# A change to a kernel

A Trainium2 kernel in raw Bass. Each change is traced through the code before it is run; then its result is given, and at the end why.

## The inputs

From the reference program:

~~~python
kernel_name = 'mk_metaformer_d1_conv_nhwc512_r4_fe1062'
_drawn_inputs = setup_inputs
def setup_inputs(seed: int=0):
    np.random.seed(seed)
    _w = jnp.asarray
    def _rec_inputs():
        import jax
        import jax.numpy as jnp
        _gk = jax.random.key(seed)
        x = -0.000125 + 0.9999 * jax.random.normal(jax.random.fold_in(_gk, 1), (16, 16, 16, 128), jnp.float32)
        return x
    x = _rec_inputs()
    def _L0_conv_setup():
        import jax, jax.numpy as jnp
        import numpy as np
        B, H, W, C = (16, 16, 16, 128)
        DIM, VDIM = (64, 64)
        key = jax.random.key(seed)
        ks = jax.random.split(key, 5)
        s = 0.02
        return {'x': jax.random.normal(ks[0], (B, H, W, C), jnp.float32), 'Wq': jax.random.normal(ks[1], (C, DIM), jnp.float32) * s, 'bq': jnp.zeros((DIM,), jnp.float32), 'Wk': jax.random.normal(ks[2], (C, VDIM), jnp.float32) * s, 'bk': jnp.zeros((VDIM,), jnp.float32), 'Wv': jax.random.normal(ks[3], (C, VDIM), jnp.float32) * s, 'bv': jnp.zeros((VDIM,), jnp.float32), 'Wr': jax.random.normal(ks[4], (DIM, C), jnp.float32) * s, 'br': jnp.zeros((C,), jnp.float32)}
    _L0_conv_all = _L0_conv_setup()
    _L0_conv_in = {k: v for k, v in _L0_conv_all.items() if k in ('Wq', 'bq', 'Wk', 'bk', 'Wv', 'bv', 'Wr', 'br')}
    del _L0_conv_all
    def _L0_ffn_setup():
        import jax, jax.numpy as jnp
        import numpy as np
        NUM_EXPERTS = 8
        TOP_K = 2
        key = jax.random.key(seed)
        ks = jax.random.split(key, 6)
        B, S, D, F, E = (2, 512, 128, 384, NUM_EXPERTS)
        scale = 0.02
        return {'x': jax.random.normal(ks[0], (B, S, D), dtype=jnp.float32), 'Wg': jax.random.normal(ks[1], (D, E), dtype=jnp.float32) * scale, 'W1': jax.random.normal(ks[2], (E, D, F), dtype=jnp.float32) * scale, 'W2': jax.random.normal(ks[3], (E, F, D), dtype=jnp.float32) * scale, 'W3': jax.random.normal(ks[4], (E, D, F), dtype=jnp.float32) * scale, 'b3': jax.random.normal(ks[5], (E, F), dtype=jnp.float32) * scale}
    _L0_ffn_all = _L0_ffn_setup()
    _L0_ffn_in = {k: v for k, v in _L0_ffn_all.items() if k in ('Wg', 'W1', 'W2', 'W3', 'b3')}
    del _L0_ffn_all
    return {'x': x, 'L0_conv_Wq': _L0_conv_in['Wq'], 'L0_conv_bq': _L0_conv_in['bq'], 'L0_conv_Wk': _L0_conv_in['Wk'], 'L0_conv_bk': _L0_conv_in['bk'], 'L0_conv_Wv': _L0_conv_in['Wv'], 'L0_conv_bv': _L0_conv_in['bv'], 'L0_conv_Wr': _L0_conv_in['Wr'], 'L0_conv_br': _L0_conv_in['br'], 'L0_ffn_Wg': _L0_ffn_in['Wg'], 'L0_ffn_W1': _L0_ffn_in['W1'], 'L0_ffn_W2': _L0_ffn_in['W2'], 'L0_ffn_W3': _L0_ffn_in['W3'], 'L0_ffn_b3': _L0_ffn_in['b3']}
def setup_inputs(seed=0):
    import zlib
    import numpy as np
    out = dict(_drawn_inputs(seed))
    spreads = {'L0_conv_bq': (0.0, 0.8),
     'L0_conv_bk': (0.0, 0.8),
     'L0_conv_bv': (0.0, 0.8),
     'L0_conv_br': (0.0, 0.1)}
    factors = {'L0_conv_Wq': 8.0,
     'L0_conv_Wk': 8.0,
     'L0_conv_Wv': 8.0,
     'L0_conv_Wr': 8.0,
     'L0_ffn_Wg': 8.0,
     'L0_ffn_W1': 7.884,
     'L0_ffn_W2': 7.832,
     'L0_ffn_W3': 7.863,
     'L0_ffn_b3': 8.0}
    for name, (base, spread) in spreads.items():
        noise = np.random.default_rng([zlib.crc32(name.encode()), seed]).standard_normal(out[name].shape)
        drawn = base * np.exp(spread * noise) if base else spread * noise
        out[name] = jnp.asarray(drawn.astype(out[name].dtype))
    for name, factor in factors.items():
        out[name] = (out[name] * factor).astype(out[name].dtype)
    return out
~~~

## The kernel

This version passes the check below. Parts that the changes do not touch are left out, as marked.

~~~python
from contextlib import ExitStack
import concourse.bass as bass
from concourse import mybir
F32 = mybir.dt.float32
F32R = mybir.dt.float32r
BF16 = mybir.dt.bfloat16
I32 = mybir.dt.int32
U32 = mybir.dt.uint32
ALU = mybir.AluOpType
ACT = mybir.ActivationFunctionType
AX = mybir.AxisListType
P = 128
LN_C_EPS = 1e-6
LN_T_EPS = 1e-5
def ds(start, size):
    return slice(start, start + size) if isinstance(start, int) else bass.ds(start, size)
class Step:
    def __init__(self, pair, offset):
        self.pair, self.offset = pair, offset
        self.par = offset % 2
        self.half = pair + offset // 2
        self.n = pair * 2 + offset
    def shift(self, k):
        return Step(self.pair, self.offset + k)
class Slot:
    def __init__(self, rnd, offset, ring, tiles):
        self.rnd, self.offset, self.size, self.tiles = rnd, offset, ring, tiles
        self.n = rnd * ring + offset
        self.par = offset % 2
        self.ring = offset % ring
        self.round = rnd + offset // ring
    def shift(self, k):
        return Slot(self.rnd, self.offset + k, self.size, self.tiles)
    def has(self, k):
        return not isinstance(self.n, int) or 0 <= self.n + k < self.tiles
def build(nc, x, Wq, bq, Wk, bk, Wv, bv, Wr, br, Wg, W1, W2, W3, b3, out):
    B, H, W, C = x.shape
    TOK = B * H * W
    NT = TOK // P
    DIM = Wq.shape[1]
    VDIM = Wk.shape[1]
    E, _, F = W1.shape
    TPU = 4
    NU = NT // TPU
    IMG = H * W
    K = 2
    KF = F // P
    REGION = TOK + P
    NS = (K * TOK + E * (P - 1)) // P
    SPARE = NS - K * TOK // P
    LOOPED = NU - 4
    ROW = P + 2
    RING = 8
    LAST_RING = 4
    DEST, WEIGHT = P, P + 1
# ... lines 56 to 61 left out
    with ExitStack() as ctx:
        def sb(name, shape, dt=F32):
            return ctx.enter_context(nc.sbuf_tensor(name, shape, dt))
        def sem(name):
            return ctx.enter_context(nc.semaphore(name))
        bank = [ctx.enter_context(nc.psum_tensor(f"bank{i}", [P, 512], F32)) for i in range(8)]
        ident = sb("ident", [P, P])
        earlier = sb("earlier", [P, P], BF16)
        all_ones = sb("all_ones", [P, P], BF16)
# ... lines 71 to 85 left out
        wq_t = sb("wq_t", [DIM, C])
        wqr = sb("wqr", [P, C])
        bq_wide = sb("bq_wide", [DIM, P])
        bqr = sb("bqr", [P, C])
        wg = sb("wg", [P, E])
# ... lines 91 to 97 stand in the diff
        mean_var = sb("mean_var", [P, 2, TPU, 2])
        var_eps = sb("var_eps", [P, 2, TPU])
        power = sb("power", [P, 2, TPU])
        rstd = sb("rstd", [P, 2, TPU])
        shift = sb("shift", [P, 2, TPU])
# ... lines 103 to 120 left out
        member = sb("member", [P, TPU, E], BF16)
# ... lines 122 to 127 left out
        place = sb("place", [P, TPU, E])
# ... lines 129 to 144 left out
        ring_upi = sb("ring_upi", [1, RING], I32)
        before_last = sb("before_last", [1, RING], I32)
        ring_tiles = sb("ring_tiles", [1, RING], I32)
        first_half = sb("first_half", [1, RING], I32)
        xs = [sb(f"xs{i}", [P, ROW]) for i in range(RING)]
# ... lines 150 to 156 stand in the diff
        w_flat = w_all[:].rearrange("p e j f -> p (e j f)")
        UC = TPU * C
# ... lines 159 to 165 stand in the diff
        small_in = sem("small_in")
        b3_in = sem("b3_in")
# ... lines 168 to 173 stand in the diff
        wqr_sb = sem("wqr_sb")
        x_in = [sem(f"x_in{i}") for i in range(2)]
        rstd_ready = sem("rstd_ready")
        shift_ready = sem("shift_ready")
# ... lines 178 to 216 left out
        waited_pool = sem("waited_pool")
# ... lines 218 to 220 left out
        table_ready = sem("table_ready")
# ... lines 222 to 224 left out
        xs_in = [sem(f"xs_in{i}") for i in range(RING)]
        xst_ps = sem("xst_ps")
        xs_hi_ready = sem("xs_hi_ready")
        xs_lo_ready = sem("xs_lo_ready")
# ... lines 229 to 248 stand in the diff
        def at_least(eng, semaphore, value):
            if not (isinstance(value, int) and value <= 0):
                eng.wait_ge(semaphore, value)
        def wait_in_front(eng, own, *waits):
            for semaphore, value in waits:
                eng.wait_ge(semaphore, value)
            eng.sem_inc(own, 1)
        def exists(u):
            return not isinstance(u.n, int) or 0 <= u.n < NU
        def mean_var_read(n):
            return [] if isinstance(n, int) and n <= 0 else [(rstd_ready, n), (shift_ready, n)]
        def wait_norms(eng, m):
            if exists(m.shift(-1)):
                eng.wait_ge(xn_ready, m.n)
            else:
                at_least(eng, tn_ready, m.n - 3)
        def run_units(eng, iteration, first=2):
            for i in range(-2, first):
                iteration(Step(0, i))
            with eng.Fori(1, 1 + LOOPED // 2) as q:
                iteration(Step(q, first - 2))
# ... lines 270 to 276 stand in the diff
            for o in range(RING):
                step(Slot(0, o, RING, NS))
# ... lines 279 to 285 stand in the diff
            ahead = min(RING, NS - s.n) if isinstance(s.n, int) else RING
            _, values = nc.values_load_multi_w_load_instructions(
                slot_expert[0:1, ds(s.n - back, back + ahead)], engines=(engine,), min_val=0, max_val=E - 1,
                skip_runtime_bounds_check_because="VectorE clamps slot_expert to 0 .. E-1 when it writes it")
            for i, value in enumerate(values):
                experts[s.offset - back + i] = value
        @block.sync
        def _(sp):
            def load_x(u):
                at_least(sp, x_in[u.par], u.half * 16)
                sp.dma_start(x_all[:, ds(u.n * TPU, TPU), :].rearrange("p (b s) c -> p b (s c)", s=2),
                             x_tok[:, ds(u.n * 2, 2), :]).then_inc(x_in[u.par], 16)
            load_x(Step(0, 0))
            for dst, src in ((wkv[:, 0:VDIM], Wk), (wkv[:, VDIM:P], Wv),
                             (bkv[0:VDIM, :], bk.unsqueeze(1)), (bkv[VDIM:P, :], bv.unsqueeze(1))):
# ... lines 301 to 306 stand in the diff
                sp.dma_start(w_all[:, :, 2, k * C:(k + 1) * C],
                             W2[:, k * P:(k + 1) * P, :].rearrange("e p d -> p e d")).then_inc(expert_in, 16)
# ... lines 309 to 316 stand in the diff
                sp.dma_start(sorted_rows[first:first + P, :], pad_rows[:, E + i, :]).then_inc(pads_in, 16)
            def free_rows(u):
                sp.wait_ge(scattered[u.par], u.half * (16 * SCATTERS) + 16 * SCATTERS)
                sp.sem_inc(rows_free, 1)
            sp.sem_inc(rows_free, 2)
# ... lines 322 to 324 left out
            sp.wait_ge(count_ready, 1)
            for e in range(E):
                n_rows = sp.value_load(count_i[0:1, e:e + 1], min_val=0, max_val=TOK)
                sp.dma_start(sorted_rows[ds(n_rows + e * REGION, P), :], pad_rows[:, e, :]).then_inc(pads_in, 16)
            sp.wait_ge(table_ready, 1)
            def load_rows(q, b):
# ... lines 331 to 333 left out
                if isinstance(s, int) and s == 0:
                    sp.wait_ge(pads_in, 16 * (E + SPARE))
                    for i in range(2):
                        sp.wait_ge(scattered[i], 16 * SCATTERS * (NU // 2))
                sp.dma_start(xs[b][:], sorted_rows[ds(first, P), :]).then_inc(xs_in[b], 16)
# ... lines 339 to 365 left out
        def _(pe):
# ... lines 367 to 373 left out
            def transpose_xn(u):
                pe.wait_ge(xn_ready, u.n + 1)
                at_least(pe, xnt_sb, u.n)
                for t in range(TPU):
                    last = nc.tensor.transpose(bank[0][:, t * P:(t + 1) * P], xn[u.par][:, t, :], ident[:])
# ... lines 379 to 383 left out
            def transpose_probs(u):
                wait_in_front(pe, waited_pe, (probs_ready, u.n + 1), *([(pk_sb, u.n)] if exists(u.shift(-1)) else []))
                for t in range(TPU):
                    last = nc.tensor.transpose(bank[2][:, t * VDIM:(t + 1) * VDIM],
# ... lines 388 to 390 left out
            def weigh_tokens(u):
                pe.wait_ge(pk_sb, u.n + 1)
                at_least(pe, mix_sb, u.n)
                for m in range(2):
                    for s in range(2):
                        last = nc.tensor.matmul(bank[3][:, m * VDIM:(m + 1) * VDIM], xn[u.par][:, 2 * m + s, :],
                                                pk[:, 2 * m + s, :], start=(s == 0), stop=(s == 1))
                last.then_inc(xk_ps, 1)
            def mix_channels(u):
                pe.wait_ge(xk_sb, u.n + 1)
                at_least(pe, wqr_sb, 2)
                for m in range(2):
                    last = nc.tensor.matmul(bank[3][VDIM:P, P + m * C:P + (m + 1) * C],
                                            xk[:, m * VDIM:(m + 1) * VDIM], wqr[:], start=True, stop=True)
                last.then_inc(mix_ps, 1)
            def attend(u):
                pe.wait_ge(mix_sb, u.n + 1)
                at_least(pe, x1_ready, u.n)
                for t in range(TPU):
                    m, s = t // 2, t % 2
                    o = bank[4][:, t * C:(t + 1) * C]
                    last = nc.tensor.matmul(o, probs[u.par][VDIM:P, m, s * P:(s + 1) * P],
                                            mix[VDIM:P, m * C:(m + 1) * C], start=True, stop=True)
                last.then_inc(attn_ps, 1)
            def transpose_tn(u):
                pe.wait_ge(tn_ready, u.n + 1)
                at_least(pe, tnt_sb, u.n)
                for t in range(TPU):
                    last = nc.tensor.transpose(bank[5][:, t * P:(t + 1) * P], row_buf[u.par][:, t, 0, 0:C], ident[:])
                last.then_inc(tnt_ps, 1)
            def route(u):
                pe.wait_ge(tnt_sb, u.n + 1)
                at_least(pe, rows_ready, u.n)
                for t in range(TPU):
                    last = nc.tensor.matmul(bank[6][:, t * E:(t + 1) * E], tn_t[:, t * P:(t + 1) * P], wg[:],
                                            start=True, stop=True)
# ... lines 427 to 436 stand in the diff
                    last = nc.tensor.matmul(o[:, (t + 1) * E:TPU * E].rearrange("p (t e) -> p t e", e=E), all_ones[:],
# ... lines 438 to 475 stand in the diff
            pe.wait_ge(pool_consts, POOL_CONSTS)
            pe.wait_ge(kv_in, 16 * 4)
            run_units(pe, iteration)
            rank(Step(0, NU - 1))
            pe.wait_ge(rows_ready, NU)
# ... lines 481 to 487 stand in the diff
                nc.tensor.transpose(bank[0][:, 0:P], xs[s.ring][:, 0:P], ident[:]).then_inc(xst_ps, 1)
            def up(s, e):
                if not s.has(1):
                    pe.wait_ge(xs_lo_ready, s.n + 1)
                for j in range(2):
# ... lines 493 to 496 left out
                    nc.tensor.matmul(o, xs_hi[s.par][:], w[1], start=False, stop=True).then_inc((h_ps, g_ps)[j], 1)
            def transpose_act(s):
                pe.wait_ge(act_ready, s.n + 1)
                for k in range(KF):
                    last = nc.tensor.transpose(bank[5 + s.par][:, k * P:(k + 1) * P],
                                               act_rows[s.par][:, k * P:(k + 1) * P], ident[:])
                last.then_inc(actt_ps, 1)
            def down(s, e):
                pe.wait_ge(act_lo_ready, s.n + 1)
                at_least(pe, y_sb, s.n)
                for k in range(KF):
# ... lines 508 to 510 left out
                    last = nc.tensor.matmul(bank[7][:, 0:C], act_lo[s.par][:, k * P:(k + 1) * P], w[:, 0:C],
                                            start=False, stop=(k == KF - 1))
                last.then_inc(y_ps, 1)
            experts = {}
            def step(s):
# ... lines 516 to 527 left out
        def _(act):
# ... lines 529 to 537 left out
            def normalise_x(u):
                act.wait_ge(shift_ready, u.n + 1)
                at_least(act, xk_ps, u.n - 1)
                for t in range(TPU):
                    last = nc.scalar.activation(xn[u.par][:, t, :],
# ... lines 543 to 549 left out
            def exp_kv(u):
                act.wait_ge(kv_bias, u.n + 1)
                at_least(act, probs_ready, u.n)
                for m in range(2):
                    last = nc.scalar.activation(exps[:, m, :], bank[1][:, m * IMG:(m + 1) * IMG], ACT.Exp,
                                                bias=exp_bias[:, m:m + 1], accum_out=exp_sum[:, m:m + 1])
                last.then_inc(exp_done, 1)
            def copy_pk(u):
                act.wait_ge(pk_ps, u.n + 1)
                at_least(act, xk_ps, u.n)
                nc.scalar.activation(pk[:], bank[2][:, 0:TPU * VDIM].rearrange("p (t v) -> p t v", t=TPU),
                                     ACT.Copy).then_inc(pk_sb, 1)
            def copy_xk(u):
                act.wait_ge(xk_ps, u.n + 1)
                at_least(act, mix_ps, u.n)
                nc.scalar.activation(xk[:], bank[3][:, 0:P], ACT.Copy).then_inc(xk_sb, 1)
# ... lines 566 to 569 left out
            def normalise_tiles(u, tiles):
                for t in tiles:
                    last = nc.scalar.activation(
                        row_buf[u.par][:, t, :, 0:C],
                        x1_all[:, ds(u.n * TPU + t, 1), :].broadcast_to([P, K, C]),
                        ACT.Identity, bias=shift[:, 1, t:t + 1], scale=rstd[:, 1, t:t + 1])
                if TPU - 1 in tiles:
                    last.then_inc(tn_ready, 1)
            def copy_tnt(u):
# ... lines 579 to 589 stand in the diff
            def exp_gap(u):
                act.wait_ge(gap_ready, u.n + 1)
                nc.scalar.activation(gap_exp[:], gap[:], ACT.Exp).then_inc(gap_exp_ready, 1)
            def iteration(i):
                new, old = i.shift(1), i.shift(-1)
# ... lines 595 to 598 left out
                if exists(i.shift(-2)):
                    exp_gap(i.shift(-2))
                if exists(old):
                    normalise_t(old)
                if exists(i):
# ... lines 604 to 609 stand in the diff
                    copy_products()
                if exists(new):
                    exp_kv(new)
                if exists(old):
# ... lines 614 to 621 stand in the diff
            nc.scalar.activation(warm[:], gap_exp[0:1, 0:1], ACT.Silu)
            def copy_rows_t(s):
# ... lines 624 to 630 stand in the diff
                nc.scalar.activation(silu_h[s.par][:], bank[1 + s.par][:, 0:F], ACT.Silu).then_inc(silu_ready, 1)
            def copy_act_t(s):
# ... lines 633 to 644 stand in the diff
                if s.has(0):
# ... lines 646 to 654 stand in the diff
                              both[:, ds((u.n * K + 1) * UC, UC)].rearrange("p (b m) -> p b m", b=2)
                              ).then_inc(out_done, 16)
            with act.Fori(0, NU // 2) as q:
# ... lines 658 to 661 left out
        def _(dve):
# ... lines 663 to 667 left out
            nc.vector.memset(all_ones[:], 1.0).then_inc(dve_consts, 1)
            dve.wait_ge(pool_consts, POOL_CONSTS)
# ... lines 670 to 673 left out
            def after(ins, semaphore, value):
                ins.then_inc(semaphore, 1)
                dve.wait_ge(semaphore, value)
            def stats_of_x(u):
                wait_in_front(dve, waited_dve, (x_in[u.par], u.half * 16 + 16))
                for t in range(TPU):
                    last = nc.vector.bn_stats(stats[:, 0, t, :],
# ... lines 681 to 683 left out
                for t in range(TPU):
                    last = nc.vector.bn_aggr(mean_var[:, 0, t, :], stats[:, 0, t, :])
                last.then_inc(bn_c_steps, 1)
            def stats_of_x1(u):
                wait_in_front(dve, waited_dve, (x1_ready, u.n + 1))
                for t in range(TPU):
                    last = nc.vector.bn_stats(stats[:, 1, t, :],
# ... lines 691 to 693 left out
                for t in range(TPU):
                    last = nc.vector.bn_aggr(mean_var[:, 1, t, :], stats[:, 1, t, :])
# ... lines 696 to 713 left out
            def max_kv(u):
# ... lines 715 to 719 left out
                nc.vector.tensor_scalar(exp_bias[:], neg_max[:], bkv[:, 0:1], None, ALU.add).then_inc(kv_bias, 1)
            def normalise_probs(u):
# ... lines 722 to 724 left out
                for m in range(2):
                    last = nc.vector.tensor_scalar(probs[u.par][:, m, :], exps[:, m, :], inv_sum[:, m:m + 1], None, ALU.mult)
                last.then_inc(probs_ready, 1)
            def add_x(u):
                dve.wait_ge(attn_ps, u.n + 1)
                dve.wait_ge(x_br_ready, u.n + 1)
                nc.vector.tensor_tensor(x1_all[:, ds(u.n * TPU, TPU), :],
                                        bank[4][:].rearrange("p (t c) -> p t c", t=TPU),
                                        x1_all[:, ds(u.n * TPU, TPU), :], ALU.add).then_inc(x1_ready, 1)
            def choose(u):
                wait_in_front(dve, waited_dve, (logits_ps, u.n + 1))
                for t in range(TPU):
                    last = nc.vector.max(top[:, t, :], bank[6][:, t * E:(t + 1) * E])
                after(last, pick_steps, u.n * 3 + 1)
                nc.vector.tensor_tensor(gap[:], top[:, :, 1], top[:, :, 0], ALU.subtract).then_inc(gap_ready, 1)
                for t in range(TPU):
                    last = nc.vector.max_index(top_idx[:, t, :], top[:, t, :], bank[6][:, t * E:(t + 1) * E])
                after(last, pick_steps, u.n * 3 + 2)
                nc.vector.tensor_tensor(swapped[:], top_idx[:, :, 0], top_idx[:, :, 1], ALU.is_gt)
                after(nc.vector.tensor_tensor(
                    chosen[:], iota_e[:].unsqueeze(1).unsqueeze(1).broadcast_to([P, K, TPU, E]),
# ... lines 746 to 758 stand in the diff
                                        ALU.subtract).then_inc(w_lo_ready, 1)
            def weigh_and_place(u):
                rows_i = row_buf[u.par][:].bitcast(I32)
                dve.wait_ge(rows_free, u.n + 1)
                for k, way in ((0, TOK), (1, -TOK)):
                    nc.vector.scalar_tensor_tensor(
                        out=rows_i[:, :, k, DEST], in0=swapped[:], scalar=float(way),
                        in1=dest_ids[:, ds(u.n * TPU, TPU), k], op0=ALU.mult, op1=ALU.add)
                dve.wait_ge(gap_exp_ready, u.n + 1)
                after(nc.vector.tensor_scalar(gap_den[:], gap_exp[:], 1.0, None, ALU.add), weight_steps, u.n * 2 + 1)
                after(nc.vector.reciprocal(row_buf[u.par][:, :, 0, WEIGHT], gap_den[:]), weight_steps, u.n * 2 + 2)
# ... lines 770 to 776 stand in the diff
                                              place[:].unsqueeze(1).broadcast_to([P, K, TPU, E]), ALU.mult),
                      place_steps, u.n * 3 + 2)
                with nc.allow_low_precision("whole numbers below 2^24, and sums of up to four ones"):
                    nc.vector.tensor_reduce(position[u.par][:], place_of[:], AX.X, ALU.add)
                    after(nc.vector.tensor_reduce(member_sum[:], member[:].rearrange("p t e -> p e t"), AX.X, ALU.add),
                          place_steps, u.n * 3 + 3)
                nc.vector.tensor_tensor(seen[:], seen[:], member_sum[:], ALU.add).then_inc(rows_ready, 1)
            def iteration(i):
                new, old = i.shift(1), i.shift(-1)
# ... lines 786 to 796 stand in the diff
                    stats_of_x(i.shift(3))
                if exists(i):
                    add_x(i)
                    stats_of_x1(i)
                if exists(old):
                    choose(old)
                if exists(i.shift(2)):
# ... lines 804 to 809 stand in the diff
            find_shift(Step(0, 0))
            dve.wait_ge(small_in, 16 * 5)
            nc.vector.tensor_copy(bq_wide[:], bq_col[:].broadcast_to([DIM, P])).then_inc(bq_wide_ready, 1)
# ... lines 813 to 837 left out
            link(nc.vector.tensor_scalar(slot_base[:], slot_e[:], float(REGION), None, ALU.mult))
            nc.vector.scalar_tensor_tensor(out=slot_row[:], in0=slot_in[:], scalar=float(P), in1=slot_base[:],
                                           op0=ALU.mult, op1=ALU.add).then_inc(table_ready, 1)
            link(nc.vector.tensor_tensor(before_last[:], ring_up[:], run[:, E - 2:E - 1].broadcast_to([1, RING]), ALU.add))
# ... lines 842 to 883 stand in the diff
                dve.wait_ge(y_in[u.ring][k], u.round * 16 + 16)
                if k == 1:
                    dve.wait_ge(half_ready, NU)
                nc.vector.tensor_tensor(y if k == 1 else x1, x1, y, ALU.add).then_inc(done, 1)
            for k, done in ((0, half_ready), (1, res_ready)):
                with dve.Fori(0, NU // LAST_RING) as q:
                    for o in range(LAST_RING):
                        add_half(Slot(q, o, LAST_RING, NU), k, done)
        @block.gpsimd
# ... lines 893 to 901 stand in the diff
            nc.gpsimd.iota(iota_ei[:], [[1, E]], base=0, channel_multiplier=0).then_inc(pool_consts, 1)
            nc.gpsimd.iota(region_i[:], [[REGION, E]], base=0, channel_multiplier=0).then_inc(pool_consts, 1)
            nc.gpsimd.iota(dest_ids[:].rearrange("p (b s) k -> p b s k", s=2), [[2 * P, NT // 2], [1, 2], [TOK, K]],
                           base=0, channel_multiplier=2).then_inc(pool_consts, 1)
            nc.gpsimd.iota(iota_si[:], [[1, NS]], base=0, channel_multiplier=0).then_inc(pool_consts, 1)
            nc.gpsimd.iota(ring_upi[:], [[-1, RING]], base=RING - 1, channel_multiplier=0).then_inc(pool_consts, 1)
            nc.gpsimd.iota(pad_rows[:].bitcast(I32)[:, :, DEST], [[P, E + SPARE]], base=K * TOK,
                           channel_multiplier=1).then_inc(pool_consts, 1)
            def scatter_rows(u):
                wait_in_front(pool, waited_pool, (tn_ready, u.n + 1), (rows_ready, u.n + 1))
                for k in range(K):
                    for t in range(TPU):
                        c = k * TPU + t
                        nc.gpsimd.indirect_dma_start(
                            out=sorted_rows.ap(),
                            out_offset=bass.IndirectOffsetOnAxis(ap=position[u.par][:, c:c + 1], axis=0),
                            in_=row_buf[u.par][:, t, k, :], in_offset=None).then_inc(scattered[u.par], 16)
            def find_rstd(m):
# ... lines 920 to 924 left out
                nc.gpsimd.tensor_tensor(var_eps[:], mean_var[:, :, :, 1], eps[:], ALU.add).then_inc(power_steps, 1)
                pool.wait_ge(power_steps, m.n + 1)
                nc.gpsimd.tensor_tensor(rstd[:], var_eps[:], power[:], ALU.pow).then_inc(rstd_ready, 1)
            def iteration(i):
                find_rstd(i.shift(2))
                if exists(i.shift(-2)):
                    scatter_rows(i.shift(-2))
            pool.wait_ge(dve_consts, 1)
# ... lines 933 to 943 stand in the diff
                    in_=ys[s.ring][:], in_offset=None).then_inc(y_out[s.ring], 16)
            for o in range(RING):
                scatter_results(Slot(0, o, RING, NS))
            with pool.Fori(1, NS // RING) as q:
# ... lines 948 to 967 left out
~~~

## The check

Each version is built for the chip and then run in the instruction-level simulator with its race detector on. The run must end, and the outputs must be finite and agree with the reference within bounds. A version can fail by a data race, a semaphore race, a deadlock, NaN or inf, wrong values, a read of memory that it has not written, or a refusal by the build. The simulator fills memory that was never written with NaN and refuses most reads of bytes that still belong to an earlier tile.

## Change 1, to the kernel above

~~~diff
--- before.py
+++ after.py
@@ -91,7 +91,9 @@
         w_all = sb("w_all", [P, E, 3, F])
         w_up = sb("w_up", [P, E, 2, 2, F], F32R)
         w_down = sb("w_down", [P, E, KF, 2, C], F32R)
-        b3_all = sb("b3_all", [P, E, F])
+        b3_row = sb("b3_row", [1, E, F])
+        center = sb("center", [P, P])
+        ones_row = sb("ones_row", [1, P])
         x_all = sb("x_all", [P, NT, C])
         x1_all = x_all
         stats = sb("stats", [P, 2, TPU, 6])
@@ -150,7 +152,6 @@
         xs_hi = [sb(f"xs_hi{i}", [P, P], F32R) for i in range(2)]
         xs_lo = [sb(f"xs_lo{i}", [P, P], F32R) for i in range(2)]
         silu_h = [sb(f"silu_h{i}", [P, F]) for i in range(2)]
-        gate = [sb(f"gate{i}", [P, F]) for i in range(2)]
         act_rows = [sb(f"act_rows{i}", [P, F]) for i in range(2)]
         act_hi = [sb(f"act_hi{i}", [P, F], F32R) for i in range(2)]
         act_lo = [sb(f"act_lo{i}", [P, F], F32R) for i in range(2)]
@@ -159,7 +160,6 @@
         both = w_flat[:, 0:NU * K * UC]
         ys = [w_flat[:, NU * K * UC + i * P:NU * K * UC + (i + 1) * P] for i in range(RING)]
         assert NU * K * UC + RING * P <= E * 3 * F
-        y_parts = [sb(f"y_parts{i}", [P, 2, C]) for i in range(2)]
         pool_consts = sem("pool_consts")
         dve_consts = sem("dve_consts")
         kv_in = sem("kv_in")
@@ -168,6 +168,9 @@
         expert_in = sem("expert_in")
         w_hi_ready = sem("w_hi_ready")
         w_lo_ready = sem("w_lo_ready")
+        centered_ps = sem("centered_ps")
+        up_hi_ready = sem("up_hi_ready")
+        up_lo_ready = sem("up_lo_ready")
         wq_t_ps = sem("wq_t_ps")
         wq_t_sb = sem("wq_t_sb")
         wqr_ps = sem("wqr_ps")
@@ -229,20 +232,19 @@
         h_ps = sem("h_ps")
         g_ps = sem("g_ps")
         silu_ready = sem("silu_ready")
-        gate_ready = sem("gate_ready")
         act_ready = sem("act_ready")
         actt_ps = sem("actt_ps")
         act_hi_ready = sem("act_hi_ready")
         act_lo_ready = sem("act_lo_ready")
         y_ps = sem("y_ps")
         y_sb = sem("y_sb")
-        y_sum = sem("y_sum")
         y_out = [sem(f"y_out{i}") for i in range(RING)]
         y_in = [[sem(f"y_in{i}_{k}") for k in range(K)] for i in range(LAST_RING)]
         half_ready = sem("half_ready")
         res_ready = sem("res_ready")
         out_done = sem("out_done")
-        POOL_CONSTS = 8
+        POOL_CONSTS = 9
+        RANK = 2 * TPU * E
         EXPERT_LOADS = 16 * (2 + KF)
         SCATTERS = K * TPU
         block = ctx.enter_context(nc.Block())
@@ -270,7 +272,7 @@
                 iteration(Step(q, first - 1))
             for i in range(first + LOOPED, NU + 1):
                 iteration(Step(0, i))
-        def run_slots(eng, step, before=None):
+        def run_slots(eng, step, before=None, behind=2):
             if before is not None:
                 before(Slot(0, 0, RING, NS))
             rounds = (NS - 1) // RING
@@ -279,7 +281,7 @@
             with eng.Fori(1, rounds) as q:
                 for o in range(RING):
                     step(Slot(q, o, RING, NS))
-            for n in range(rounds * RING, NS + 2):
+            for n in range(rounds * RING, NS + behind):
                 step(Slot(0, n, RING, NS))
         def load_experts(s, experts, engine):
             back = 0 if isinstance(s.n, int) and s.n == 0 else 4
@@ -301,6 +303,8 @@
                 sp.dma_start(dst, src).then_inc(kv_in, 16)
             for u in range(1, 4):
                 load_x(Step(0, u))
+            sp.dma_start(b3_row[:].rearrange("p e f -> p (e f)"),
+                         b3.rearrange("e f -> (e f)").unsqueeze(0)).then_inc(b3_in, 16)
             sp.dma_start(w_all[:, :, 0, :], W1.rearrange("e c f -> c e f")).then_inc(expert_in, 16)
             sp.dma_start(w_all[:, :, 1, :], W3.rearrange("e c f -> c e f")).then_inc(expert_in, 16)
             for k in range(KF):
@@ -309,8 +313,6 @@
             with sp.Fori(2, NU // 2) as q:
                 load_x(Step(q, 0))
                 load_x(Step(q, 1))
-            sp.dma_start(b3_all[:].rearrange("p e f -> p (e f)"),
-                         b3.rearrange("e f -> (e f)").partition_broadcast(P)).then_inc(b3_in, 16)
             sp.wait_ge(pool_consts, POOL_CONSTS)
             for i in range(SPARE):
                 first = E * REGION + i * P
@@ -427,10 +429,10 @@
                 last.then_inc(logits_ps, 1)
             def rank(u):
                 pe.wait_ge(member_ready, u.n + 1)
-                o = bank[7]
-                nc.tensor.matmul(o[:, 0:TPU * E], earlier[:], member[:].rearrange("p t e -> p (t e)"),
+                o = bank[6][:, RANK:RANK + TPU * E]
+                nc.tensor.matmul(o, earlier[:], member[:].rearrange("p t e -> p (t e)"),
                                  start=True, stop=False)
-                nc.tensor.matmul(o[:, 0:TPU * E].rearrange("p (t e) -> p t e", e=E), all_ones[:],
+                nc.tensor.matmul(o.rearrange("p (t e) -> p t e", e=E), all_ones[:],
                                  seen[:].unsqueeze(1).broadcast_to([P, TPU, E]), start=False, stop=False)
                 for t in range(TPU - 1):
                     rest = TPU - 1 - t
@@ -438,38 +440,51 @@
                                             member[:, t:t + 1, :].broadcast_to([P, rest, E]),
                                             start=False, stop=(rest == 1))
                 last.then_inc(rank_ps, 1)
-            def keep_busy(free_bank, n):
+            def keep_busy(n):
                 for _ in range(n):
-                    nc.tensor.matmul(bank[free_bank][:].rearrange("p (a b) -> p a b", a=4), all_ones[:],
+                    nc.tensor.matmul(bank[0][:].rearrange("p (a b) -> p a b", a=4), all_ones[:],
                                      all_ones[:].unsqueeze(1).broadcast_to([P, 4, P]), start=True, stop=True)
+            def center_up(u, j):
+                if j == 0:
+                    at_least(pe, expert_in, EXPERT_LOADS)
+                    at_least(pe, b3_in, 16)
+                at_least(pe, up_lo_ready, u.n * 2 + j)
+                o = bank[7][:, 0:F]
+                up_w = w_all[:, ds(u.n, 1), j, :].rearrange("p a f -> p (a f)")
+                last = nc.tensor.matmul(o, center[:], up_w, start=True, stop=(j == 0))
+                if j == 1:
+                    last = nc.tensor.matmul(o, ones_row[:], b3_row[:, ds(u.n, 1), :].rearrange("p a f -> p (a f)"),
+                                            start=False, stop=True)
+                last.then_inc(centered_ps, 1)
             def iteration(i):
                 new, old = i.shift(1), i.shift(-1)
-                keep_busy(7, 3)
+                keep_busy(3)
                 if exists(new):
                     transpose_xn(new)
-                keep_busy(7, 1)
+                if exists(old):
+                    center_up(old, 0)
                 if exists(i):
                     transpose_probs(i)
-                keep_busy(7, 1)
                 if exists(i.shift(-2)):
                     rank(i.shift(-2))
-                keep_busy(6, 1)
                 if exists(new):
                     project_kv(new)
                 if isinstance(i.n, int) and i.n == -1:
                     weights_product()
-                keep_busy(6, 2)
+                keep_busy(2)
                 if exists(i):
                     weigh_tokens(i)
-                    keep_busy(6, 2)
+                    keep_busy(2)
                     mix_channels(i)
-                keep_busy(6, 3)
+                keep_busy(2)
                 if exists(old):
                     transpose_tn(old)
-                keep_busy(6, 1)
+                keep_busy(1)
                 if exists(i):
                     attend(i)
-                keep_busy(6, 3)
+                if exists(old):
+                    center_up(old, 1)
+                keep_busy(2)
                 if exists(old):
                     route(old)
             pe.wait_ge(dve_consts, 2)
@@ -481,7 +496,7 @@
             nc.tensor.matmul(bank[7][:, 0:E], all_ones[:], seen[:], start=True, stop=True).then_inc(counts_ps, 1)
             pe.wait_ge(table_ready, 1)
             pe.wait_ge(w_lo_ready, E)
-            keep_busy(7, 24)
+            keep_busy(24)
             def transpose_rows(s):
                 at_least(pe, xs_lo_ready, s.n)
                 pe.wait_ge(xs_in[s.ring], 16 * s.round + 16)
@@ -579,11 +594,12 @@
                 act.wait_ge(tnt_ps, u.n + 1)
                 at_least(act, logits_ps, u.n)
                 nc.scalar.activation(tn_t[:], bank[5][:], ACT.Copy).then_inc(tnt_sb, 1)
-            def round_weights(u):
+            def round_up_weights(u, j):
+                act.wait_ge(centered_ps, u.n * 2 + j + 1)
+                nc.scalar.activation(w_up[:, ds(u.n, 1), j, 0, :].rearrange("p a f -> p (a f)"),
+                                     bank[7][:, 0:F], ACT.Copy).then_inc(up_hi_ready, 1)
+            def round_down_weights(u):
                 act.wait_ge(expert_in, EXPERT_LOADS)
-                nc.scalar.activation(w_up[:, ds(u.n, 1), :, 0, :].rearrange("p a j f -> p (a j) f"),
-                                     w_all[:, ds(u.n, 1), 0:2, :].rearrange("p a j f -> p (a j) f"),
-                                     ACT.Copy).then_inc(w_hi_ready, 1)
                 nc.scalar.activation(w_down[:, ds(u.n, 1), :, 0, :].rearrange("p a k c -> p (a k) c"),
                                      w_all[:, ds(u.n, 1), 2, :].rearrange("p a (k c) -> p (a k) c", k=KF),
                                      ACT.Copy).then_inc(w_hi_ready, 1)
@@ -604,6 +620,8 @@
                     copy_xk(i)
                 if exists(old):
                     normalise_tiles(old, [TPU - 1])
+                if exists(old):
+                    round_up_weights(old, 0)
                 first = isinstance(i.n, int) and i.n == -1
                 if first:
                     normalise_x(i.shift(2))
@@ -614,8 +632,10 @@
                     copy_tnt(old)
                 if exists(i.shift(2)) and not first:
                     normalise_x(i.shift(2))
+                if exists(old):
+                    round_up_weights(old, 1)
                 if exists(i):
-                    round_weights(i)
+                    round_down_weights(i)
             run_units(act, iteration)
             exp_gap(Step(0, NU - 1))
             act.wait_ge(rows_ready, NU)
@@ -624,7 +644,7 @@
                 act.wait_ge(xst_ps, s.n + 1)
                 at_least(act, g_ps, s.n - 1)
                 at_least(act, xs_lo_ready, s.n - 1)
-                nc.scalar.activation(xs_hi[s.par][:], bank[0][:, 0:P], ACT.Copy).then_inc(xs_hi_ready, 1)
+                nc.scalar.activation(xs_hi[s.par][:], bank[0][:, 0:P], ACT.Copy, bias=1.0).then_inc(xs_hi_ready, 1)
             def silu(s):
                 act.wait_ge(h_ps, s.n + 1)
                 at_least(act, act_ready, s.n - 1)
@@ -633,12 +653,6 @@
                 act.wait_ge(actt_ps, s.n + 1)
                 at_least(act, y_ps, s.n - 1)
                 nc.scalar.activation(act_hi[s.par][:], bank[5 + s.par][:, 0:F], ACT.Copy).then_inc(act_hi_ready, 1)
-            def scale_result(s):
-                act.wait_ge(y_ps, s.n + 1)
-                at_least(act, y_sum, s.n - 1)
-                nc.scalar.activation(y_parts[s.par][:].rearrange("p a c -> p (a c)"),
-                                     bank[7][:, 0:2 * C], ACT.Copy,
-                                     scale=xs[s.ring][:, WEIGHT:WEIGHT + 1]).then_inc(y_sb, 1)
             def step(s):
                 if s.has(1):
                     copy_rows_t(s.shift(1))
@@ -646,9 +660,7 @@
                     silu(s)
                 if s.has(-1):
                     copy_act_t(s.shift(-1))
-                if s.has(-2):
-                    scale_result(s.shift(-2))
-            run_slots(act, step, copy_rows_t)
+            run_slots(act, step, copy_rows_t, behind=1)
             def store(u):
                 act.wait_ge(res_ready, u.n + 1)
                 act.dma_start(out_tok[:, ds(u.n * 2, 2), :],
@@ -746,13 +758,14 @@
                     top_idx[:, :, 0:K].rearrange("p t k -> p k t").unsqueeze(3).broadcast_to([P, K, TPU, E]),
                     ALU.is_equal), pick_steps, u.n * 3 + 3)
                 nc.vector.tensor_tensor(member[:], chosen[:, 0], chosen[:, 1], ALU.add).then_inc(member_ready, 1)
-            def split_up_weights(u):
-                dve.wait_ge(w_hi_ready, u.n * 2 + 2)
-                nc.vector.tensor_tensor(w_up[:, ds(u.n, 1), :, 1, :].rearrange("p a j f -> p (a j) f"),
-                                        w_all[:, ds(u.n, 1), 0:2, :].rearrange("p a j f -> p (a j) f"),
-                                        w_up[:].bitcast(F32)[:, ds(u.n, 1), :, 0, :].rearrange("p a j f -> p (a j) f"),
-                                        ALU.subtract)
+            def split_up_weights(u, j):
+                dve.wait_ge(up_hi_ready, u.n * 2 + j + 1)
+                nc.vector.tensor_tensor(w_up[:, ds(u.n, 1), j, 1, :].rearrange("p a f -> p (a f)"),
+                                        bank[7][:, 0:F],
+                                        w_up[:].bitcast(F32)[:, ds(u.n, 1), j, 0, :].rearrange("p a f -> p (a f)"),
+                                        ALU.subtract).then_inc(up_lo_ready, 1)
             def split_down_weights(u):
+                dve.wait_ge(w_hi_ready, u.n + 1)
                 nc.vector.tensor_tensor(w_down[:, ds(u.n, 1), :, 1, :].rearrange("p a k c -> p (a k) c"),
                                         w_all[:, ds(u.n, 1), 2, :].rearrange("p a (k c) -> p (a k) c", k=KF),
                                         w_down[:].bitcast(F32)[:, ds(u.n, 1), :, 0, :].rearrange("p a k c -> p (a k) c"),
@@ -770,7 +783,8 @@
                 nc.vector.tensor_tensor(row_buf[u.par][:, :, 1, WEIGHT], gap_exp[:], row_buf[u.par][:, :, 0, WEIGHT],
                                         ALU.mult)
                 dve.wait_ge(rank_ps, u.n + 1)
-                after(nc.vector.tensor_tensor(place[:], bank[7][:, 0:TPU * E].rearrange("p (t e) -> p t e", e=E),
+                after(nc.vector.tensor_tensor(place[:],
+                                              bank[6][:, RANK:RANK + TPU * E].rearrange("p (t e) -> p t e", e=E),
                                               region[:].unsqueeze(1).broadcast_to([P, TPU, E]), ALU.add),
                       place_steps, u.n * 3 + 1)
                 after(nc.vector.tensor_tensor(place_of[:].rearrange("p (k t) e -> p k t e", k=K), chosen[:],
@@ -786,11 +800,11 @@
                 if exists(new):
                     max_kv(new)
                 if exists(old):
-                    split_up_weights(old)
+                    split_down_weights(old)
                 if exists(i):
                     add_mix_bias(i)
                 if exists(old):
-                    split_down_weights(old)
+                    split_up_weights(old, 0)
                 if exists(new):
                     normalise_probs(new)
                 if exists(i.shift(3)):
@@ -804,6 +818,8 @@
                     add_br(i.shift(2))
                 if exists(old):
                     weigh_and_place(old)
+                if exists(old):
+                    split_up_weights(old, 1)
                 if not isinstance(i.n, int) or i.n < NU:
                     find_shift(i.shift(3))
             stats_of_x(Step(0, 0))
@@ -842,42 +858,39 @@
             link(nc.vector.tensor_single_scalar(ring_tiles[:], before_last[:], RING.bit_length() - 1,
                                                 ALU.arith_shift_right))
             nc.vector.tensor_scalar(first_half[:], ring_tiles[:], 1.0, 16.0, ALU.max, ALU.mult).then_inc(half_table, 1)
-            dve.wait_ge(table_ready, 1)
-            dve.wait_ge(b3_in, 16)
-            def add_b3(s, e):
+            def gated(s):
                 dve.wait_ge(g_ps, s.n + 1)
-                nc.vector.tensor_tensor(gate[s.par][:], bank[3 + s.par][:, 0:F],
-                                        b3_all[:, ds(e, 1), :].rearrange("p a f -> p (a f)"),
-                                        ALU.add).then_inc(gate_ready, 1)
-            def gated(s):
-                dve.wait_ge(gate_ready, s.n + 1)
                 dve.wait_ge(silu_ready, s.n + 1)
                 at_least(dve, actt_ps, s.n - 1)
-                nc.vector.tensor_tensor(act_rows[s.par][:], silu_h[s.par][:], gate[s.par][:],
-                                        ALU.mult).then_inc(act_ready, 1)
+                nc.vector.scalar_tensor_tensor(out=act_rows[s.par][:], in0=bank[3 + s.par][:, 0:F],
+                                               scalar=xs[s.ring][:, WEIGHT:WEIGHT + 1], in1=silu_h[s.par][:],
+                                               op0=ALU.mult, op1=ALU.mult).then_inc(act_ready, 1)
             def split_rows(s):
                 dve.wait_ge(xs_hi_ready, s.n + 1)
                 at_least(dve, g_ps, s.n - 1)
-                nc.vector.tensor_tensor(xs_lo[s.par][:], bank[0][:, 0:P], xs_hi[s.par][:].bitcast(F32),
-                                        ALU.subtract).then_inc(xs_lo_ready, 1)
+                nc.vector.scalar_tensor_tensor(out=xs_lo[s.par][:], in0=bank[0][:, 0:P], scalar=1.0,
+                                               in1=xs_hi[s.par][:].bitcast(F32), op0=ALU.add,
+                                               op1=ALU.subtract).then_inc(xs_lo_ready, 1)
             def split_act(s):
                 dve.wait_ge(act_hi_ready, s.n + 1)
                 at_least(dve, y_ps, s.n - 1)
                 nc.vector.tensor_tensor(act_lo[s.par][:], bank[5 + s.par][:, 0:F], act_hi[s.par][:].bitcast(F32),
                                         ALU.subtract).then_inc(act_lo_ready, 1)
-            dve_experts = {}
+            def sum_result(s):
+                dve.wait_ge(y_ps, s.n + 1)
+                at_least(dve, y_out[s.ring], s.round * 16)
+                nc.vector.tensor_reduce(ys[s.ring][:], bank[7][:, 0:2 * C].rearrange("p (a c) -> p c a", a=2),
+                                        AX.X, ALU.add).then_inc(y_sb, 1)
             def step(s):
-                if s.has(0):
-                    if s.ring == 0:
-                        load_experts(s, dve_experts, mybir.EngineType.DVE)
+                if s.has(-3):
+                    sum_result(s.shift(-3))
                 if s.has(1):
                     split_rows(s.shift(1))
                 if s.has(0):
-                    add_b3(s, dve_experts[s.offset])
                     gated(s)
                 if s.has(-1):
                     split_act(s.shift(-1))
-            run_slots(dve, step, split_rows)
+            run_slots(dve, step, split_rows, behind=3)
             def add_half(u, k, done):
                 x1 = x1_all[:, ds(u.n * TPU, TPU), :].rearrange("p t c -> p (t c)")
                 y = both[:, ds((u.n * K + k) * UC, UC)]
@@ -893,9 +906,13 @@
         def _(pool):
             nc.gpsimd.memset(ident[:], 0.0)
             nc.gpsimd.memset(earlier[:], 1.0)
+            nc.gpsimd.memset(center[:], -1.0 / P)
+            nc.gpsimd.memset(ones_row[:], 1.0 / P)
             nc.gpsimd.memset(pad_rows[:], 0.0).then_inc(pool_steps, 1)
             pool.wait_ge(pool_steps, 1)
             nc.gpsimd.affine_select(out=ident[:], in_=ident[:], compare_op=ALU.not_equal, fill=1.0, base=0,
+                                    pattern=[[-1, P]], channel_multiplier=1).then_inc(pool_consts, 1)
+            nc.gpsimd.affine_select(out=center[:], in_=center[:], compare_op=ALU.not_equal, fill=1.0 - 1.0 / P, base=0,
                                     pattern=[[-1, P]], channel_multiplier=1).then_inc(pool_consts, 1)
             nc.gpsimd.affine_select(out=earlier[:], in_=earlier[:], compare_op=ALU.is_gt, fill=0.0, base=0,
                                     pattern=[[1, P]], channel_multiplier=-1).then_inc(pool_consts, 1)
@@ -933,11 +950,7 @@
             run_units(pool, iteration)
             scatter_rows(Step(0, NU - 1))
             def scatter_results(s):
-                pool.wait_ge(y_sb, s.n + 1)
-                at_least(pool, y_out[s.ring], s.round * 16)
-                nc.gpsimd.tensor_tensor(ys[s.ring][:], y_parts[s.par][:, 0, :], y_parts[s.par][:, 1, :],
-                                        ALU.add).then_inc(y_sum, 1)
-                wait_in_front(pool, waited_pool, (y_sum, s.n + 1))
+                wait_in_front(pool, waited_pool, (y_sb, s.n + 1))
                 nc.gpsimd.indirect_dma_start(
                     out=result_rows.ap(),
                     out_offset=bass.IndirectOffsetOnAxis(ap=xs[s.ring][:].bitcast(I32)[:, DEST:DEST + 1], axis=0),
~~~

### Trace

1. The hunks, in order.
- `b3_all` becomes `b3_row` [1,E,F]; `center` and `ones_row` are new; `gate` and `y_parts` go.
- Semaphores `centered_ps`, `up_hi_ready`, `up_lo_ready` are added; `gate_ready` and `y_sum` go; `POOL_CONSTS` 9, `RANK` 64.
- `run_slots` gets `behind`. SP loads `b3_row` early.
- PE: rank moves from bank 7 to bank 6 columns 64:96; `keep_busy` writes only bank 0; `center_up` writes bank 7 columns 0:384.
- ACT: `round_up_weights` reads bank 7, `round_down_weights` reads `w_all`; `copy_rows_t` adds 1.0; `scale_result` goes.
- DVE: `split_up_weights(u, j)` reads bank 7; place reads bank 6; `gated` applies WEIGHT; `split_rows` adds 1; `sum_result` writes `ys`.
- Pool: `center`, `ones_row`; `scatter_results` only scatters.

2. Arithmetic. `center` is I − 1/128, so `center_up` with j=0 gives W minus its column mean. For j=1 the `ones_row` matmul adds b3/128 to each of 128 rows. With x+1 as the row, (x+1)·Wc = x·W − sum(x)·mean + 0, and b3/128 contributes b3 + sum(x)·b3/128. Token rows are layer-normalised by `normalise_tiles`, so sum(x) is near 0. Padding rows carry WEIGHT 0, so their products vanish. The routing weight moves ahead of the linear down projection. The values agree.

3. Constants. Counted increments of `pool_consts`: three affine_selects, then iotas for `iota_ei`, `region_i`, `dest_ids`, `iota_si`, `ring_upi`, `pad_rows`: 9. The memsets of `center` and `ones_row` precede the `pool_steps` wait, on the same partitions per core. PE waits for 9 before `run_units`. `b3_row` is waited through `b3_in` 16 at j=0. Each new operand has its writer.

4. Does `keep_busy` in bank 0 spoil a transpose? TOK=4096, NT=32, NU=8. In iteration i, `transpose_xn(new)` is followed by `center_up`, `transpose_probs`, `rank`, `project_kv(new)`, with no filler between. `project_kv` consumes the copy of bank 0; its wait lines are left out, but it needs `xnt_sb` for its input. The next filler follows it, and the next iteration's `keep_busy(3)` comes later still. The product bank is in left-out lines; in the passing code bank 0 is rewritten by `transpose_xn(1)`, gated by `xn_ready` from before `copy_products`, which argues against bank 0 there. Nothing printed fails.

5. Bank 6 shared by logits and rank. `choose(u)` reads columns 0:32, then increments `member_ready`; `rank(u)` waits u+1, so the logits reads are over. Next, `route(u+1)` waits `rows_ready` ≥ u+1, which follows the place read of unit u. Trip i=2: rank(0), later route(1) with `rows_ready` ≥ 1. Last: rank(7) after the loop waits `member_ready` 8. The rank accumulation group is contiguous on PE, so no start flag intervenes. Ordered.

6. Bank 7 in the loop. `center_up(u,0)` waits `up_lo_ready` 2u, `center_up(u,1)` waits 2u+1. ACT waits `centered_ps` 2u+j+1, copies, increments `up_hi_ready`; DVE waits that, subtracts, increments `up_lo_ready`. Unit 0: values 0,1; unit 4: 8,9; unit 7: 14,15, ending at 16. Each overwrite inside the loop is guarded by the previous DVE read.

7. Could these waits lock the engines? In iteration i, DVE's `split_up_weights(old, 0)` needs ACT after `copy_xk(i)`, which needs `weigh_tokens(i)`, which needs probs of i from DVE's previous iteration. PE's `center_up(old, 0)` needs DVE's last item of iteration i−1, which needs ACT's and PE's iteration i−1. `center_up(old,1)` needs only the j=0 split, earlier on DVE than `add_x(i)`. `split_down_weights(old)` needs `w_hi_ready` i, made in ACT's iteration i−1. No cycle appears.

8. Who guards the last content of bank 7 when the loop ends? After `run_units`, PE does `rank(Step(0, NU - 1))`, `pe.wait_ge(rows_ready, NU)`, then `nc.tensor.matmul(bank[7][:, 0:E], all_ones[:], seen[:], ...)`. Earlier the last bank 7 read was the place read, ahead of the eighth `rows_ready`. Now DVE's iteration i=8 runs `weigh_and_place(7)`, whose final add increments `rows_ready` to 8, and only afterwards `split_up_weights(7, 1)`, which waits `up_hi_ready` 16 and reads `bank[7][:, 0:F]`.

9. Is there another edge? ACT's read is covered: `exp_gap(7)` follows `round_up_weights(7, 1)` on ACT's FIFO queue, and `weigh_and_place(7)` waits `gap_exp_ready` 8. That same chain makes `up_hi_ready` 16 already true, so the DVE split starts just as PE is released. `up_lo_ready` 16 is awaited by nobody before the counts matmul; `table_ready` and `w_lo_ready` waits come after it. The write of columns 0:8 overlaps the read of 0:384 on all partitions, unordered. The Trainium skill's PSUM page also makes a TensorE write with a VectorE read of one bank and quadrant a collision. This is a real fault.

10. Remaining places. In the slot phase `table_ready` is incremented by DVE after the last split, so `w_up` is complete before `up`. `sum_result` waits `y_ps` s+1, and `down` waits `y_sb` s; DVE is its only reader of bank 7. `ys` reuse waits `y_out`; y_sb orders the scatter. The ys area ends at 8192+1024 = 9216, the size of `w_flat`. WEIGHT is read in `gated` before y_ps and hence before the scatter that frees the row tile.

11. The weighing: values, banks 0 and 6 and the waits inside the loop hold. The one fault is the counts matmul writing bank 7 beside the final `split_up_weights(7, 1)` read, missing an order on every schedule and met before any output is compared. The forecast is a data race on PSUM bank 7.

Verdict before the run: it fails with a data race (chance of passing: 4 in 100).

### Result

The version deadlocked.

~~~text
DeadlockException: Deadlock detected!
simulate(): machine quiescent with 7 timeline(s) still parked — deadlock:
  Core 0: ACT waits for PE, PE waits for DVE, DVE waits for ACT.
  The program has branches, so an instruction said to be still to come may never run.
  Core 0: ACT is stuck at I-2985 (EventSemaphore, just before kernel.py:575): pk_ps (Sem127) is 2 and must be >= 3. PE I-976 (Matmult, kernel.py:389) would add 1, but comes 6 instructions after I-5587, where PE is stuck; 3 more instructions would add to it.
  Core 0: PE is stuck at I-5587 (FusedRegOps, just before kernel.py:454): up_lo_ready (Sem110) is 1 and must be >= 2. DVE I-3807 (TensorTensor, kernel.py:763) adds 1 on each pass of its loop, and DVE is stuck in that loop at I-3990; 11 more instructions would add to it.
  Core 0: DVE is stuck at I-3990 (TensorScalarPtr, kernel.py:781): gap_exp_ready (Sem141) is 0 and must be >= 1. ACT I-2990 (Activation, kernel.py:608) would add 1, but comes 3 instructions after I-2985, where ACT is stuck; 5 more instructions would add to it.
  Core 0: SP is stuck at I-132 (EventSemaphore): scattered0 (Sem145) is 0 and must be >= 128. PL I-5150 (DMACopy, kernel.py:932) would add 16, but comes 2 instructions after I-5147, where PL is stuck; 23 more instructions would add to it.
  Core 0: PL is stuck at I-5147 (EventSemaphore, just before kernel.py:932): rows_ready (Sem143) is 0 and must be >= 1. DVE I-4005 (TensorTensor, kernel.py:797) would add 1, but comes 8 instructions after I-3990, where DVE is stuck; 5 more instructions would add to it.
~~~

## Trying a fix

The message gives a cycle. DVE waits in `weigh_and_place(0)`, trip 1, for `gap_exp_ready` 1. ACT's `exp_gap(0)` belongs to trip 2, behind `copy_pk(2)`, which needs `pk_ps` 3. PE would raise it in `transpose_probs(2)`, but `center_up(1, 0)` stands in front and waits for `up_lo_ready` 1 * 2 + 0 = 2. The second increment is `split_up_weights(0, 1)`, which the change put behind `weigh_and_place(0)` on DVE. SP and Pool only wait behind this, for `scattered0` 128 and `rows_ready` 1. The j=1 split must precede the gap wait. Directly before `weigh_and_place(old)` it still follows `choose(old)`, and it also precedes the eighth `rows_ready`, which releases the counts matmul into bank 7. Delaying the counts alone would leave the cycle.

~~~diff
--- before.py
+++ after.py
@@ -818,7 +818,7 @@
                     add_br(i.shift(2))
                 if exists(old):
+                    split_up_weights(old, 1)
+                if exists(old):
                     weigh_and_place(old)
-                if exists(old):
-                    split_up_weights(old, 1)
                 if not isinstance(i.n, int) or i.n < NU:
                     find_shift(i.shift(3))
~~~

In trip i the moved split needs ACT's `round_up_weights(old, 1)` and PE's `center_up(old, 1)`, both of trip i and needing nothing from `weigh_and_place(old)`. So `up_lo_ready` reaches 2 before DVE waits for the gap, and the final bank 7 read precedes `rows_ready` 8. No count or space changes. The remaining risk is the slot phase, which the deadlock hid: its PE order and row reloads are partly left out, and the values were never compared. Chance of passing: 84 in 100.

The patched version passed the check.

The run confirms the swap within the simulator's check; the patched version was not run on a chip. It cures the cycle and orders the counts matmul behind the last loop split. All of the change stays, but `weigh_and_place(old)` can no longer start before that split. "The j=1 split must precede the gap wait" is too strong: PE's `center_up(old, 0)` behind `rank(i.shift(-2))` would also open the cycle, though not order the counts.

## Why change 1 failed

The deciding rule comes from the code and the message: each queue halts at its wait, so an increment placed behind it does not come until that wait is met, and it never comes where the wait itself needs that increment. Before the change PE waited for no weight split inside the loop, only for `w_lo_ready` after it.

A shorter cycle stood behind the reported one: `weigh_and_place(0)` also waits for `rank_ps` 1, which `rank(i.shift(-2))` gives only after the same `center_up`. The swap opens both. A chip would hang too, since the Trainium skill's page on debugging hangs names unsatisfiable semaphore waits as a cause.

The trace in hindsight. Step 7 went wrong. It says that PE's `center_up(old, 0)` needs "DVE's last item of iteration i−1, which needs ACT's and PE's iteration i−1". The calls between were never walked. `weigh_and_place` in DVE's iteration i−1 handles unit i−2, and PE's `rank(i.shift(-2))` and ACT's `exp_gap(i.shift(-2))` handle that unit in iteration i. All those lines are printed. Step 5 had already placed rank(0) in trip 2, and step 9 used the late `exp_gap(7)`, without carrying either back to step 7.

The race of steps 8 and 9 follows from the printed waits, but the run never reached it, because the deadlock comes first. Step 11 is right that the order is missing, but wrong to forecast the race as the result, and its statement that "the waits inside the loop hold" repeats the error of step 7. The patched version does not have the race, since the split now precedes the eighth `rows_ready` increment on DVE.

To carry over. When a producer step is appended to a pipelined iteration behind calls that consume a neighbour engine's next iteration, write out each wait ahead of it with its unit number, and check that the neighbour reaches the matching increment without first needing the appended step.
